# A change to a kernel

A Trainium2 kernel in Tile for eight cores. Each change is traced through the code before it is run; then its result is given, and at the end why.

## The inputs

From the reference program:

~~~python
kernel_name = 'mk_conv_seq_d2_conv_nchw128_r2_482877'
~~~

The reference program's inputs, by name, type and shape, before any split over the cores:

~~~text
x: bfloat16 [8, 64, 64, 64]
L0_conv_k_td: bfloat16 [9, 64, 64]
L0_conv_k_dt: bfloat16 [9, 64, 64]
L0_conv_k_lr: bfloat16 [9, 64, 64]
L0_conv_k_rl: bfloat16 [9, 64, 64]
L1_conv_gn1_w: bfloat16 [64]
L1_conv_gn1_b: bfloat16 [64]
L1_conv_w_qkv: bfloat16 [384, 64]
L1_conv_w_out: bfloat16 [64, 128]
L1_conv_gn2_w: bfloat16 [64]
L1_conv_gn2_b: bfloat16 [64]
~~~

## The kernel

This version passes the check below.

~~~python
import concourse.bass as bass
import concourse.tile as tile
from concourse import mybir
from concourse.replica_groups import get_cc_xor_peer_info
BF = mybir.dt.bfloat16
F32 = mybir.dt.float32
ALU = mybir.AluOpType
ACTF = mybir.ActivationFunctionType
def input_shard_spec():
    return {"x": (("core_a", "core_b", "hbm"), None, None, None)}
def kernel(tc, ins, outs):
    nc = tc.nc
    out = outs[0]
    x = ins["x"]
    kins = [ins["L0_conv_k_td"], ins["L0_conv_k_dt"], ins["L0_conv_k_lr"], ins["L0_conv_k_rl"]]
    g1w, g1b = ins["L1_conv_gn1_w"], ins["L1_conv_gn1_b"]
    g2w, g2b = ins["L1_conv_gn2_w"], ins["L1_conv_gn2_b"]
    wqkv, wout = ins["L1_conv_w_qkv"], ins["L1_conv_w_out"]
    with (
        tc.sbuf_pool(name="sb", bufs=1) as sb,
        tc.sbuf_pool(name="rot", bufs=3) as rot,
        tc.psum_pool(name="psA", bufs=3) as psA,
        tc.psum_pool(name="psT", bufs=1) as psT,
        tc.psum_pool(name="psO", bufs=1) as psO,
    ):
        W = [sb.tile([128, 5, 128], BF, name=f"W{i}") for i in range(4)]
        XR = sb.tile([128, 4098], BF, name="XR")
        xf = x[0].rearrange("c h w -> c (h w)")
        def load_w(i, eng):
            k = kins[i]
            nc.gpsimd.memset(W[i][:], 0.0)
            for pi in range(2):
                for po in range(2):
                    if pi == po:
                        src, d0, n = k[0:9:2], 0, 5
                    elif pi == 1:
                        src, d0, n = k[1:9:2], 0, 4
                    else:
                        src, d0, n = k[1:9:2], 1, 4
                    eng.dma_start(
                        out=W[i][64 * pi : 64 * pi + 64, d0 : d0 + n, 64 * po : 64 * po + 64],
                        in_=src.rearrange("t i o -> i t o"),
                    )
        nc.sync.dma_start(out=XR[0:64, 1 : 1 + 1024], in_=xf[:, 0:1024])
        nc.scalar.dma_start(out=XR[64:128, 0:1024], in_=xf[:, 0:1024])
        load_w(0, nc.sync)
        nc.sync.dma_start(out=XR[0:64, 1 + 1024 : 1 + 4096], in_=xf[:, 1024:4096])
        nc.scalar.dma_start(out=XR[64:128, 1024:4096], in_=xf[:, 1024:4096])
        for i in range(1, 4):
            load_w(i, nc.sync)
        WIN = sb.tile([128, 5, 128], BF, name="WIN")
        WO = sb.tile([64, 128], BF, name="WO")
        nc.gpsimd.memset(WIN[:], 0.0)
        nc.sync.dma_start(out=WIN[:, 0, 0:64], in_=wqkv[0:128, :])
        nc.sync.dma_start(out=WIN[:, 1, 64:128], in_=wqkv[0:128, :])
        nc.sync.dma_start(out=WIN[:, 2, 0:64], in_=wqkv[128:256, :])
        nc.sync.dma_start(out=WIN[:, 3, 64:128], in_=wqkv[128:256, :])
        nc.sync.dma_start(out=WIN[:, 4, 0:64], in_=wqkv[256:384, :])
        nc.sync.dma_start(out=WIN[:, 4, 64:128], in_=wqkv[256:384, :])
        nc.sync.dma_start(out=WO[:], in_=wout[:, :])
        GNP = sb.tile([128, 4], BF, name="GNP")
        for j, v in enumerate((g1w, g1b, g2w, g2b)):
            for e in range(2):
                nc.sync.dma_start(out=GNP[64 * e : 64 * e + 64, j : j + 1], in_=v.rearrange("(c o) -> c o", o=1))
        GN = sb.tile([128, 4], F32, name="GN")
        nc.gpsimd.tensor_copy(out=GN[:], in_=GNP[:])
        IDN = sb.tile([128, 128], BF, name="IDN")
        nc.gpsimd.memset(IDN[:], 1.0)
        nc.gpsimd.affine_select(out=IDN[:], in_=IDN[:], pattern=[[1, 128]], compare_op=ALU.is_equal,
                                fill=0.0, base=0, channel_multiplier=-1)
        HM = sb.tile([128, 4, 32], F32, name="HM")
        nc.gpsimd.memset(HM[:], 1.0)
        nc.gpsimd.affine_select(out=HM[:], in_=HM[:], pattern=[[-32, 4], [0, 32]], compare_op=ALU.is_ge,
                                fill=0.0, base=0, channel_multiplier=1)
        nc.gpsimd.affine_select(out=HM[:], in_=HM[:], pattern=[[32, 4], [0, 32]], compare_op=ALU.is_ge,
                                fill=0.0, base=31, channel_multiplier=-1)
        CB = sb.tile([128, 2, 32, 2], F32, name="CB")
        nc.gpsimd.memset(CB[:], 0.0)
        for base in (0, 64, -64):
            T = sb.tile([128, 2, 32, 2], F32, name=f"CBT{base+64}")
            nc.gpsimd.memset(T[:], 0.25)
            nc.gpsimd.affine_select(out=T[:], in_=T[:], pattern=[[-64, 2], [-2, 32], [0, 2]],
                                    compare_op=ALU.is_ge, fill=0.0, base=-base, channel_multiplier=1)
            nc.gpsimd.affine_select(out=T[:], in_=T[:], pattern=[[64, 2], [2, 32], [0, 2]],
                                    compare_op=ALU.is_ge, fill=0.0, base=1 + base, channel_multiplier=-1)
            nc.gpsimd.tensor_tensor(out=CB[:], in0=CB[:], in1=T[:], op=ALU.add)
        NH = sb.tile([128, 1], F32, name="NH")
        nc.gpsimd.memset(NH[:], -0.5)
        NEG1 = sb.tile([128, 1], F32, name="NEG1")
        nc.gpsimd.memset(NEG1[:], -1.0)
        C1 = sb.tile([128, 128], BF, name="C1")
        nc.gpsimd.memset(C1[:], 1.0 / 128)
        ON = sb.tile([128, 512], BF, name="ON")
        nc.gpsimd.memset(ON[:], 1.0)
        EPS = sb.tile([128, 64], BF, name="EPS")
        nc.gpsimd.memset(EPS[:], 1e-6)
        SEL2 = sb.tile([128, 32, 4, 32], BF, name="SEL2")
        nc.gpsimd.memset(SEL2[:], 1.0)
        nc.gpsimd.affine_select(out=SEL2[:], in_=SEL2[:], pattern=[[-4, 32], [-1, 4], [0, 32]],
                                compare_op=ALU.is_equal, fill=0.0, base=0, channel_multiplier=1)
        BIG = sb.tile([128, 33 * 128], BF, name="BIG")
        nc.gpsimd.memset(BIG[:], 0.0)
        SEL = sb.tile([128, 128], F32, name="SEL")
        nc.gpsimd.memset(SEL[:], 1.0)
        nc.gpsimd.affine_select(out=SEL[:], in_=SEL[:], pattern=[[0, 128]], compare_op=ALU.is_equal,
                                fill=0.0, base=-64, channel_multiplier=1)
        HM4 = HM[:, :, 0]
        XT = sb.tile([128, 16, 2, 128], BF, name="XT")
        nc.gpsimd.memset(XT[:, :, :, 64:128], 1.0)
        WT = sb.tile([128, 5, 128], BF, name="WT")
        WOT = sb.tile([128, 64], BF, name="WOT")
        for j in range(5):
            pt = psT.tile([128, 512], BF, name="pt")
            nc.tensor.transpose(pt[:, 0:128], WIN[:, j, :], IDN[:])
            nc.scalar.copy(out=WT[:, j, :], in_=pt[:, 0:128])
        pt = psT.tile([128, 512], BF, name="pt")
        nc.tensor.transpose(pt[:, 0:64], WO[:], IDN[0:64, 0:64])
        nc.scalar.copy(out=WOT[:], in_=pt[:, 0:64])
        Y1 = sb.tile([128, 64, 32], BF, name="Y1")
        Y2 = sb.tile([128, 64, 32], BF, name="Y2")
        C3 = sb.tile([128, 64, 32], BF, name="C3")
        Y3 = sb.tile([128, 64, 32], BF, name="Y3")
        Z = sb.tile([128, 64, 32], BF, name="Z")
        R = sb.tile([128, 2048], BF, name="R")
        xv = XR[:, 1:4097].rearrange("p (h w t) -> p h w t", w=32, t=2)
        def conv(Wt, src):
            p = psA.tile([128, 512], F32, name="a")
            for n, d in enumerate((0, -1, 1, -2, 2)):
                lo, hi = max(0, -d), 32 - max(0, d)
                nc.tensor.matmul(p[:, lo:hi], Wt[:, d + 2, :], src[:, lo + d : hi + d],
                                 start=(n == 0), stop=(n == 4))
            return p
        def step(Wt, prev, cur, new):
            p = conv(Wt, prev)
            nc.vector.scalar_tensor_tensor(out=new, in0=p[:, 0:32], scalar=0.0, in1=cur,
                                           op0=ALU.max, op1=ALU.add)
        nc.vector.tensor_copy(out=Y1[:, 0, :], in_=xv[:, 0, :, 0])
        for h in range(1, 64):
            step(W[0], Y1[:, h - 1, :], xv[:, h, :, 0], Y1[:, h, :])
        c3v = C3[:].rearrange("p (w t) h -> p w t h", t=2)
        def to_c3(src, h):
            hp, h2 = h % 2, h // 2
            for wp in range(2):
                eng = nc.scalar if wp == 0 else nc.gpsimd
                o = c3v[64 * hp : 64 * hp + 64, :, wp, h2]
                i = src[64 * wp : 64 * wp + 64, h, :]
                if wp == 0:
                    nc.scalar.copy(out=o, in_=i)
                else:
                    nc.gpsimd.tensor_copy(out=o, in_=i)
        to_c3(Y1, 63)
        prev = Y1[:, 63, :]
        for h in range(62, -1, -1):
            step(W[1], prev, Y1[:, h, :], Y2[:, h, :])
            prev = Y2[:, h, :]
            to_c3(Y2, h)
        prev = C3[:, 0, :]
        nc.scalar.copy(out=Y3[:, 0, :], in_=C3[:, 0, :])
        for w in range(1, 64):
            step(W[2], prev, C3[:, w, :], Y3[:, w, :])
            prev = Y3[:, w, :]
        rv = R[:].rearrange("p (h t w) -> p h t w", t=2, w=64)
        ST = sb.tile([128, 2, 16], F32, name="ST")
        def finish_cols(g):
            w0 = 4 * g
            for hp in range(2):
                for a in range(2):
                    o = rv[64 * a : 64 * a + 64, :, hp, w0 : w0 + 4]
                    i = Z[64 * hp : 64 * hp + 64, w0 : w0 + 4, 16 * a : 16 * a + 16].rearrange("p w h -> p h w")
                    nc.gpsimd.tensor_copy(out=o, in_=i)
            zz = Z[:, w0 : w0 + 4, :]
            j1 = rot.tile([128, 4, 32], BF, name="j1")
            j2 = rot.tile([128, 4, 32], BF, name="j2")
            nc.scalar.activation(out=j1[:], in_=zz, func=ACTF.Identity, accum_out=ST[:, 0, g : g + 1])
            nc.scalar.activation(out=j2[:], in_=zz, func=ACTF.Square, accum_out=ST[:, 1, g : g + 1])
            pt = psT.tile([128, 512], BF, name="pt")
            nc.tensor.transpose(pt[:, 0:128], zz.rearrange("p w h -> p (w h)"), IDN[:])
            nc.scalar.copy(out=XT[:, g, :, 0:64], in_=pt[:, 0:128].rearrange("p (e c) -> p e c", e=2))
        nc.scalar.copy(out=Z[:, 63, :], in_=Y3[:, 63, :])
        prev = Y3[:, 63, :]
        for w in range(62, -1, -1):
            step(W[3], prev, Y3[:, w, :], Z[:, w, :])
            prev = Z[:, w, :]
            if w % 4 == 0:
                finish_cols(w // 4)
        def gn_affine(S, n, wcol, bcol, nm):
            pg = psA.tile([128, 512], F32, name="a")
            nc.tensor.matmul(pg[:, 0:2], CB[:].rearrange("p a g t -> p (a g t)"), S, start=True, stop=True)
            m = sb.tile([128, 2], F32, name=nm + "m")
            nc.vector.tensor_scalar(out=m[:], in0=pg[:, 0:2], scalar1=1.0 / n, scalar2=None, op0=ALU.mult)
            v = sb.tile([128, 4], F32, name=nm + "v")
            nc.vector.tensor_tensor(out=v[:, 0:1], in0=m[:, 0:1], in1=m[:, 0:1], op=ALU.mult)
            nc.vector.tensor_tensor(out=v[:, 0:1], in0=m[:, 1:2], in1=v[:, 0:1], op=ALU.subtract)
            nc.vector.tensor_scalar(out=v[:, 3:4], in0=v[:, 0:1], scalar1=1e-5, scalar2=None, op0=ALU.add)
            nc.gpsimd.tensor_tensor(out=v[:, 1:2], in0=v[:, 3:4], in1=NH[:], op=ALU.pow)
            st = sb.tile([128, 2], F32, name=nm + "st")
            nc.vector.tensor_tensor(out=st[:, 0:1], in0=v[:, 1:2], in1=GN[:, wcol : wcol + 1], op=ALU.mult)
            nc.vector.tensor_tensor(out=v[:, 2:3], in0=m[:, 0:1], in1=st[:, 0:1], op=ALU.mult)
            nc.vector.tensor_tensor(out=st[:, 1:2], in0=GN[:, bcol : bcol + 1], in1=v[:, 2:3], op=ALU.subtract)
            return st
        S1 = sb.tile([128, 2], F32, name="S1")
        nc.vector.reduce_sum(S1[:], ST[:], axis=mybir.AxisListType.X)
        st1 = gn_affine(S1[:], 2048.0, 0, 1, "g1")
        XNZ = sb.tile([128, 2048], BF, name="XNZ")
        XNR = sb.tile([128, 2048], BF, name="XNR")
        zf = Z[:].rearrange("p w h -> p (w h)")
        nc.vector.tensor_scalar(out=XNZ[:], in0=zf, scalar1=st1[:, 0:1], scalar2=st1[:, 1:2], op0=ALU.mult, op1=ALU.add)
        nc.vector.tensor_scalar(out=XNR[:], in0=R[:], scalar1=st1[:, 0:1], scalar2=st1[:, 1:2], op0=ALU.mult, op1=ALU.add)
        s2 = sb.tile([128, 1], F32, name="s2")
        nc.scalar.copy(out=s2[0:64, :], in_=st1[0:64, 0:1])
        nc.scalar.copy(out=s2[64:128, :], in_=st1[64:128, 1:2])
        WV = sb.tile([128, 128], F32, name="WV")
        nc.gpsimd.tensor_scalar(out=WV[:], in0=WT[:, 4, :], scalar1=s2[:, 0:1], scalar2=None, op0=ALU.mult)
        def elu1(p, dst):
            e = rot.tile([128, 512], BF, name="e")
            nc.scalar.activation(out=e[:], in_=p[:], func=ACTF.Exp, bias=NEG1[:, 0:1])
            nc.vector.scalar_tensor_tensor(out=dst, in0=e[:], scalar=1.0, in1=p[:], op0=ALU.min, op1=ALU.max)
        KT = sb.tile([128, 8, 512], BF, name="KT")
        Q = sb.tile([128, 8, 512], BF, name="Q")
        pG = psT.tile([128, 512], F32, name="pt")
        wk = WT[:, 2:4, :].rearrange("p a b -> p (a b)")
        for j in range(8):
            p = psA.tile([128, 512], F32, name="a")
            nc.tensor.matmul(p[:], C1[:], ON[:], start=True, stop=False, skip_group_check=True)
            for u in range(2):
                c = 2 * j + u
                nc.tensor.matmul(p[:, 256 * u : 256 * u + 256], XNZ[:, 128 * c : 128 * c + 128],
                                 wk, start=False, stop=(u == 1), skip_group_check=True)
            elu1(p, KT[:, j, :])
            for u in range(2):
                for e in range(2):
                    nc.tensor.matmul(pG[:, 0:128], XT[:, 2 * j + u, e, :], KT[:, j, 256 * u + 128 * e : 256 * u + 128 * e + 128],
                                     start=(j == 0 and u == 0 and e == 0), stop=(j == 7 and u == 1 and e == 1))
        for j in range(8):
            e, b = j % 2, j // 2
            p = psA.tile([128, 512], F32, name="a")
            nc.tensor.matmul(p[:], C1[:], ON[:], start=True, stop=False)
            nc.tensor.matmul(p[:], WT[:, e, :], XNR[:, 512 * b : 512 * b + 512], start=False, stop=True)
            elu1(p, Q[:, j, :])
        GS = sb.tile([128, 128], F32, name="GS")
        nc.vector.tensor_copy(out=GS[:], in_=pG[:, 0:128])
        hm = HM[:].rearrange("p a b -> p (a b)")
        pk = psA.tile([128, 512], F32, name="a")
        nc.tensor.matmul(pk[:, 0:128], WV[:], GS[:], start=True, stop=True)
        nc.tensor.matmul(pk[:, 128:132], GS[:], SEL[:, 0:4], start=True, stop=True, skip_group_check=True)
        nc.vector.tensor_tensor(out=BIG[:, 0 : 132 * 32].rearrange("p (s q) -> p s q", q=132)[:, :, 0:4],
                                in0=pk[:, 128:132].unsqueeze(1).broadcast_to([128, 32, 4]),
                                in1=HM4.unsqueeze(1).broadcast_to([128, 32, 4]), op=ALU.mult)
        KV = sb.tile([128, 128], BF, name="KV")
        nc.vector.tensor_tensor(out=KV[:], in0=pk[:, 0:128], in1=hm, op=ALU.mult)
        M = sb.tile([128, 2, 128], BF, name="M")
        nc.gpsimd.memset(M[:], 0.0)
        pm = psA.tile([128, 512], F32, name="a")
        nc.tensor.matmul(pm[:, 0:64], KV[:], WOT[:], start=True, stop=True)
        nc.scalar.copy(out=M[:, 0, 0:64], in_=pm[:, 0:64])
        nc.scalar.copy(out=M[:, 1, 64:128], in_=pm[:, 0:64])
        ST2 = sb.tile([128, 2, 4], F32, name="ST2")
        PO = []
        RC = sb.tile([128, 2, 64], BF, name="RC")
        for half in range(2):
            pq = psA.tile([128, 512], F32, name="a")
            nc.tensor.matmul(pq[:, 0:64], C1[:], EPS[:], start=True, stop=False)
            for s in range(32):
                nc.tensor.matmul(pq[:, 0:64], BIG[:, 128 * s : 128 * s + 128],
                                 Q[:, 4 * half + s // 8, 64 * (s % 8) : 64 * (s % 8) + 64],
                                 start=False, stop=(s == 31))
            with nc.allow_low_precision(reason="bf16 operand of a matmul"):
                nc.vector.reciprocal(out=RC[:, half], in_=pq[:, 0:64])
            for b in range(2 * half, 2 * half + 2):
                po = psO.tile([128, 512], F32, name=f"o{b}")
                PO.append(po)
                for e in range(2):
                    j = 2 * b + e
                    p = psA.tile([128, 512], F32, name="a")
                    for u in range(8):
                        nc.tensor.matmul(p[:, 64 * u : 64 * u + 64],
                                         SEL2[:, 8 * (j % 4) + u].rearrange("p h d -> p (h d)"), RC[:, half],
                                         start=(u == 0), stop=True, skip_group_check=True)
                    qn = rot.tile([128, 512], BF, name="qn")
                    nc.vector.tensor_tensor(out=qn[:], in0=Q[:, j, :], in1=p[:], op=ALU.mult)
                    nc.tensor.matmul(po[:], M[:, e, :], qn[:], start=(e == 0), stop=(e == 1))
                j1 = rot.tile([128, 512], BF, name="s1")
                j2 = rot.tile([128, 512], BF, name="s2")
                nc.scalar.activation(out=j1[:], in_=po[:], func=ACTF.Identity, accum_out=ST2[:, 0, b : b + 1])
                nc.scalar.activation(out=j2[:], in_=po[:], func=ACTF.Square, accum_out=ST2[:, 1, b : b + 1])
        S2 = sb.tile([128, 2], F32, name="S2")
        nc.vector.reduce_sum(S2[:], ST2[:], axis=mybir.AxisListType.X)
        st2 = gn_affine(S2[:], 2048.0, 2, 3, "g2")
        F = sb.tile([128, 2048], BF, name="F")
        for b in range(4):
            r = R[:, 512 * b : 512 * b + 512]
            f = F[:, 512 * b : 512 * b + 512]
            t = rot.tile([128, 512], BF, name="ft")
            if b % 2 == 0:
                nc.scalar.activation(out=t[:], in_=PO[b][:], func=ACTF.Identity, bias=st2[:, 1:2], scale=st2[:, 0:1])
                nc.vector.tensor_tensor(out=f, in0=t[:], in1=r, op=ALU.add)
            else:
                nc.vector.scalar_tensor_tensor(out=t[:], in0=PO[b][:], scalar=st2[:, 0:1], in1=r, op0=ALU.mult, op1=ALU.add)
                nc.vector.tensor_scalar(out=f, in0=t[:], scalar1=st2[:, 1:2], scalar2=None, op0=ALU.add)
        ALL = sb.tile([128, 8, 2048], BF, name="ALL")
        ov = out.rearrange("b c (a h) w -> b a c (h w)", a=2)
        ET = mybir.EngineType
        def store(b, src):
            for a, eng in ((0, nc.sync), (1, nc.scalar)):
                eng.dma_start(out=ov[b, a], in_=src[64 * a : 64 * a + 64])
        with tc.collective(replica_groups=[list(range(8))], shared_outs=[ALL[:]], sems=7) as cc:
            for arm in tc.SwitchCoreId([ET.Pool, ET.SP, ET.Activation], n=128):
                r = arm.logical % 8
                base = arm.logical - r
                if r == 0:
                    cc.wait_entry_barrier(synchronizes=[ALL[:]])
                    store(0, F[:])
                    for q in range(1, 8):
                        info = get_cc_xor_peer_info(base + q, q)
                        n = bin(info.peer_dma_mask).count("1")
                        cc.wait_inc(cc.sems[q - 1], n, acquire=[ALL[:, q, :]])
                        store(q, ALL[:, q, :])
                else:
                    info = get_cc_xor_peer_info(arm.logical, r)
                    cc.remote_dma(ALL[:, r, :], F[:], remote_sem=cc.sems[r - 1], pid=info.peer_pid,
                                  routing_id=info.peer_routing_id, dma_engine_mask=info.peer_dma_mask)
~~~

## The check

Each version is built for the chip and then run in the instruction-level simulator with its race detector on. The run must end, and the outputs must be finite and agree with the reference within bounds. A version can fail by a data race, a semaphore race, a deadlock, NaN or inf, wrong values, a read of memory that it has not written, or a refusal by the build. The simulator fills memory that was never written with NaN and refuses most reads of bytes that still belong to an earlier tile. Tile gives a tile its slot at its first write; tiles of one tag take their slots in the order in which the code first writes them, while other ready work may be reordered; a deadlock over slots is found when the kernel is built. The race detector takes semaphore waits and drains, with what follows from them, as order. Queue order serves between TensorE's matmuls and transposes, except in the row-tile case below; on another engine it does not order a compute instruction's write after an earlier compute instruction's read, whatever the distance. It also counts as data races, when nothing orders them, two engines on one PSUM bank and 32-partition quadrant, reads included; two matmuls from different row tiles of one tiling mode into one bank and quadrant; and two Pool instructions in which different Q7 cores both read or both write the same 16 partitions, the cores being counted from each operand's start partition. A wait on an engine's compute instruction covers its earlier compute instructions. Most reads of SBUF or PSUM bytes last written under another tensor's name are refused, padding included.

## Change 1, to the kernel above

~~~diff
--- before.py
+++ after.py
@@ -16,6 +16,7 @@
     g1w, g1b = ins["L1_conv_gn1_w"], ins["L1_conv_gn1_b"]
     g2w, g2b = ins["L1_conv_gn2_w"], ins["L1_conv_gn2_b"]
     wqkv, wout = ins["L1_conv_w_qkv"], ins["L1_conv_w_out"]
+    PE = mybir.EngineType.PE
     with (
         tc.sbuf_pool(name="sb", bufs=1) as sb,
         tc.sbuf_pool(name="rot", bufs=3) as rot,
@@ -26,28 +27,20 @@
         W = [sb.tile([128, 5, 128], BF, name=f"W{i}") for i in range(4)]
         XR = sb.tile([128, 4098], BF, name="XR")
         xf = x[0].rearrange("c h w -> c (h w)")
-        def load_w(i, eng):
-            k = kins[i]
-            nc.gpsimd.memset(W[i][:], 0.0)
-            for pi in range(2):
-                for po in range(2):
-                    if pi == po:
-                        src, d0, n = k[0:9:2], 0, 5
-                    elif pi == 1:
-                        src, d0, n = k[1:9:2], 0, 4
-                    else:
-                        src, d0, n = k[1:9:2], 1, 4
-                    eng.dma_start(
-                        out=W[i][64 * pi : 64 * pi + 64, d0 : d0 + n, 64 * po : 64 * po + 64],
-                        in_=src.rearrange("t i o -> i t o"),
-                    )
-        nc.sync.dma_start(out=XR[0:64, 1 : 1 + 1024], in_=xf[:, 0:1024])
-        nc.scalar.dma_start(out=XR[64:128, 0:1024], in_=xf[:, 0:1024])
-        load_w(0, nc.sync)
-        nc.sync.dma_start(out=XR[0:64, 1 + 1024 : 1 + 4096], in_=xf[:, 1024:4096])
-        nc.scalar.dma_start(out=XR[64:128, 1024:4096], in_=xf[:, 1024:4096])
+        def load_w(i):
+            k = kins[i].rearrange("t i o -> i t o")
+            wv = W[i][:].rearrange("p d (q o) -> p (d q) o", q=2)
+            nc.vector.memset(wv[0:64, 9, :], 0.0)
+            nc.vector.memset(wv[64:128, 0, :], 0.0)
+            nc.sync.dma_start(out=wv[0:64, 0:9, :], in_=k)
+            nc.scalar.dma_start(out=wv[64:128, 1:10, :], in_=k)
+        load_w(0)
+        nc.sync.dma_start(out=XR[0:64, 0:512], in_=xf[:, 0:512])
+        nc.scalar.dma_start(out=XR[64:128, 1 : 1 + 512], in_=xf[:, 0:512])
+        nc.sync.dma_start(out=XR[0:64, 512:4096], in_=xf[:, 512:4096])
+        nc.scalar.dma_start(out=XR[64:128, 1 + 512 : 1 + 4096], in_=xf[:, 512:4096])
         for i in range(1, 4):
-            load_w(i, nc.sync)
+            load_w(i)
         WIN = sb.tile([128, 5, 128], BF, name="WIN")
         WO = sb.tile([64, 128], BF, name="WO")
         nc.gpsimd.memset(WIN[:], 0.0)
@@ -109,13 +102,14 @@
         nc.gpsimd.memset(XT[:, :, :, 64:128], 1.0)
         WT = sb.tile([128, 5, 128], BF, name="WT")
         WOT = sb.tile([128, 64], BF, name="WOT")
-        for j in range(5):
+        def wt_transpose(j):
             pt = psT.tile([128, 512], BF, name="pt")
-            nc.tensor.transpose(pt[:, 0:128], WIN[:, j, :], IDN[:])
-            nc.scalar.copy(out=WT[:, j, :], in_=pt[:, 0:128])
-        pt = psT.tile([128, 512], BF, name="pt")
-        nc.tensor.transpose(pt[:, 0:64], WO[:], IDN[0:64, 0:64])
-        nc.scalar.copy(out=WOT[:], in_=pt[:, 0:64])
+            if j < 5:
+                nc.tensor.transpose(pt[:, 0:128], WIN[:, j, :], IDN[:])
+                nc.scalar.copy(out=WT[:, j, :], in_=pt[:, 0:128])
+            else:
+                nc.tensor.transpose(pt[:, 0:64], WO[:], IDN[0:64, 0:64])
+                nc.scalar.copy(out=WOT[:], in_=pt[:, 0:64])
         Y1 = sb.tile([128, 64, 32], BF, name="Y1")
         Y2 = sb.tile([128, 64, 32], BF, name="Y2")
         C3 = sb.tile([128, 64, 32], BF, name="C3")
@@ -129,60 +123,72 @@
                 lo, hi = max(0, -d), 32 - max(0, d)
                 nc.tensor.matmul(p[:, lo:hi], Wt[:, d + 2, :], src[:, lo + d : hi + d],
                                  start=(n == 0), stop=(n == 4))
+            f = psO.tile([128, 512], F32, name="o3")
+            nc.tensor.matmul(f[:, 0:400], Wt[:, 0, :], XR[:, 0:400], start=True, stop=True)
             return p
         def step(Wt, prev, cur, new):
             p = conv(Wt, prev)
             nc.vector.scalar_tensor_tensor(out=new, in0=p[:, 0:32], scalar=0.0, in1=cur,
                                            op0=ALU.max, op1=ALU.add)
-        nc.vector.tensor_copy(out=Y1[:, 0, :], in_=xv[:, 0, :, 0])
-        for h in range(1, 64):
-            step(W[0], Y1[:, h - 1, :], xv[:, h, :, 0], Y1[:, h, :])
         c3v = C3[:].rearrange("p (w t) h -> p w t h", t=2)
         def to_c3(src, h):
             hp, h2 = h % 2, h // 2
             for wp in range(2):
-                eng = nc.scalar if wp == 0 else nc.gpsimd
-                o = c3v[64 * hp : 64 * hp + 64, :, wp, h2]
-                i = src[64 * wp : 64 * wp + 64, h, :]
+                o = c3v[64 - 64 * hp : 128 - 64 * hp, :, wp, h2]
+                i = src[64 - 64 * wp : 128 - 64 * wp, h, :]
                 if wp == 0:
                     nc.scalar.copy(out=o, in_=i)
                 else:
                     nc.gpsimd.tensor_copy(out=o, in_=i)
-        to_c3(Y1, 63)
-        prev = Y1[:, 63, :]
-        for h in range(62, -1, -1):
-            step(W[1], prev, Y1[:, h, :], Y2[:, h, :])
-            prev = Y2[:, h, :]
-            to_c3(Y2, h)
-        prev = C3[:, 0, :]
-        nc.scalar.copy(out=Y3[:, 0, :], in_=C3[:, 0, :])
-        for w in range(1, 64):
-            step(W[2], prev, C3[:, w, :], Y3[:, w, :])
-            prev = Y3[:, w, :]
         rv = R[:].rearrange("p (h t w) -> p h t w", t=2, w=64)
-        ST = sb.tile([128, 2, 16], F32, name="ST")
-        def finish_cols(g):
-            w0 = 4 * g
+        NST = 17
+        ST = sb.tile([128, 2, NST], F32, name="ST")
+        def finish_cols(w0, n, g):
             for hp in range(2):
                 for a in range(2):
-                    o = rv[64 * a : 64 * a + 64, :, hp, w0 : w0 + 4]
-                    i = Z[64 * hp : 64 * hp + 64, w0 : w0 + 4, 16 * a : 16 * a + 16].rearrange("p w h -> p h w")
+                    o = rv[64 * a : 64 * a + 64, :, hp, w0 : w0 + n]
+                    i = Z[64 - 64 * hp : 128 - 64 * hp, w0 : w0 + n, 16 * a : 16 * a + 16].rearrange("p w h -> p h w")
                     nc.gpsimd.tensor_copy(out=o, in_=i)
-            zz = Z[:, w0 : w0 + 4, :]
+            zz = Z[:, w0 : w0 + n, :]
             j1 = rot.tile([128, 4, 32], BF, name="j1")
             j2 = rot.tile([128, 4, 32], BF, name="j2")
-            nc.scalar.activation(out=j1[:], in_=zz, func=ACTF.Identity, accum_out=ST[:, 0, g : g + 1])
-            nc.scalar.activation(out=j2[:], in_=zz, func=ACTF.Square, accum_out=ST[:, 1, g : g + 1])
-            pt = psT.tile([128, 512], BF, name="pt")
-            nc.tensor.transpose(pt[:, 0:128], zz.rearrange("p w h -> p (w h)"), IDN[:])
+            nc.scalar.activation(out=j1[:, 0:n], in_=zz, func=ACTF.Identity, accum_out=ST[:, 0, g : g + 1])
+            nc.scalar.activation(out=j2[:, 0:n], in_=zz, func=ACTF.Square, accum_out=ST[:, 1, g : g + 1])
+        def to_tokens(g):
+            pt = psO.tile([128, 512], BF, name=f"o{g%2}")
+            nc.tensor.transpose(pt[:, 0:128], Z[:, 4 * g : 4 * g + 4, :].rearrange("p w h -> p (w h)"), IDN[:])
             nc.scalar.copy(out=XT[:, g, :, 0:64], in_=pt[:, 0:128].rearrange("p (e c) -> p e c", e=2))
-        nc.scalar.copy(out=Z[:, 63, :], in_=Y3[:, 63, :])
-        prev = Y3[:, 63, :]
-        for w in range(62, -1, -1):
-            step(W[3], prev, Y3[:, w, :], Z[:, w, :])
-            prev = Z[:, w, :]
-            if w % 4 == 0:
-                finish_cols(w // 4)
+        with tc.manual_schedule(engines={PE}):
+            step(W[0], xv[:, 0, :, 0], xv[:, 1, :, 0], Y1[:, 1, :])
+            for h in range(2, 64):
+                step(W[0], Y1[:, h - 1, :], xv[:, h, :, 0], Y1[:, h, :])
+                if h >= 40 and h % 4 == 0:
+                    wt_transpose((h - 40) // 4)
+            nc.gpsimd.tensor_copy(out=Y1[:, 0, :], in_=xv[:, 0, :, 0])
+            to_c3(Y1, 63)
+            prev = Y1[:, 63, :]
+            for h in range(62, -1, -1):
+                step(W[1], prev, Y1[:, h, :], Y2[:, h, :])
+                prev = Y2[:, h, :]
+                to_c3(Y2, h)
+            prev = C3[:, 0, :]
+            nc.gpsimd.tensor_copy(out=Y3[:, 0, :], in_=C3[:, 0, :])
+            for w in range(1, 64):
+                step(W[2], prev, C3[:, w, :], Y3[:, w, :])
+                prev = Y3[:, w, :]
+            nc.scalar.copy(out=Z[:, 63, :], in_=Y3[:, 63, :])
+            prev = Y3[:, 63, :]
+            for w in range(62, -1, -1):
+                step(W[3], prev, Y3[:, w, :], Z[:, w, :])
+                prev = Z[:, w, :]
+                if w % 4 == 0 and w > 0:
+                    finish_cols(w, 4, w // 4)
+                if w == 1:
+                    finish_cols(1, 3, 16)
+                if w % 4 == 2 and w < 60:
+                    to_tokens(w // 4 + 1)
+            finish_cols(0, 1, 0)
+            to_tokens(0)
         def gn_affine(S, n, wcol, bcol, nm):
             pg = psA.tile([128, 512], F32, name="a")
             nc.tensor.matmul(pg[:, 0:2], CB[:].rearrange("p a g t -> p (a g t)"), S, start=True, stop=True)
~~~

### Trace

1. Hunks in order.
 - `PE` names an engine type.
 - `load_w` now fills each W through `wv`, a [128, 10, 64] view, with two Vector memsets and two DMAs. The XR loads swap halves: low partitions at columns 0..4095, high partitions at 1..4096.
 - The six weight transposes become `wt_transpose(j)`, tag `pt`.
 - `conv` gains a sixth matmul into psO tag `o3`, reading `XR[:, 0:400]`.
 - `to_c3` and the R copies swap halves. ST grows to 17 columns.
 - `to_tokens` uses psO tags `o0`/`o1`.
 - The scans move inside `tc.manual_schedule(engines={PE})`. Copies of row 0 of Y1 and Y3 move to Pool.

2. Weights: do the ten slots hold the right taps? Slot s = 2d+q. With the swapped load, `xv = XR[:, 1:4097]` gives low partitions x[2w+1] (odd) and high partitions x[2w] (even) at t=0.
 - Low input, q=0: slot 2d holds k[2d]. The offset is 2(d-2), so tap 2d is right.
 - Low input, q=1 (even output): k[2d+1]. The offset is 2(d-2)+1, so tap 2d+1 is right. Slot 9 has no tap and `nc.vector.memset(wv[0:64, 9, :], 0.0)` clears it.
 - High input: slot s holds k[s-1]. For q=0 that is k[2d-1], at offset 2(d-2)-1, right; for q=1 it is k[2d]. Slot 0 is cleared.
 
 Every byte of W is written: low slots 0..8 and 9, high slots 1..9 and 0. Memset and DMA regions are disjoint, so their order does not matter.

3. XR: which bytes are written? Low half: `XR[0:64, 0:512]` and `XR[0:64, 512:4096]`, columns 0..4095. High half: `XR[64:128, 1 : 1 + 512]` and `XR[64:128, 1 + 512 : 1 + 4096]`, columns 1..4096. Unwritten are low 4096, low 4097, high 4097 and high column 0. No memset of XR is printed, and XR is a tile of its own in a pool with bufs=1, so no other name supplies those bytes.
 Scan reads: `xv[:, h, :, 0]` touches column 1+64h+2w. First trip h=0 or 1: columns 1..63 and 65..127. Middle h=32: 2049..2111. Last h=63: 4033..4095. All are written in both halves, so the real data path is sound.

4. The added matmul: `nc.tensor.matmul(f[:, 0:400], Wt[:, 0, :], XR[:, 0:400], start=True, stop=True)`. Does it read only written bytes? The moving operand spans all 128 partitions, columns 0..399. Low half 0..399 is covered by the first load. High half 1..399 is covered, but `XR[64:128, 0]` is not: the high load starts at column 1. So 64 bf16 elements that no instruction writes enter the array on the first `conv` call, the h=1 step, and on each of the other 251 calls.
 Does anything soften this? The contraction runs over all 128 partitions, and even a zero weight times NaN is NaN, so f column 0 is affected in every output partition. The result f is never read, so the poison stays out of `out`. The read itself still occurs, on every schedule.

5. Does f damage the real accumulation? f has its own tag `o3`. psA has 3 banks, psT 1, psO tags o0..o3 4: 8 in all, exactly the eight banks. A [128, 512] F32 tile is one bank. `start=True` clears the written-bits of the `o3` bank only, so p is unharmed. Only TensorE touches f, and the Trainium skill states that matmuls start and complete in program order. The later `po` for b=3 uses the same slot, opening with `start=(e == 0)`.

6. Transposes: h = 40, 44, 48, 52, 56, 60 gives j = 0..5, so all five WT columns and WOT are written before WV, wk and the WOT matmul. Tag `pt` rotates through one slot, each released after its ScalarE copy, and pG comes later in code. With PE in code order, each transpose waits on a copy whose producer sits earlier on PE, so no slot cycle appears.

7. Token transposes: w=58 gives g=15, when Z 60..63 exist (63 from the ScalarE copy). Middle w=30: g=8, Z 32..35 done. Last w=2: g=1, Z 4..7 done; then `to_tokens(0)` follows the loop. All 16 groups are written. Tags o0/o1 alternate, then serve `po` for b=0,1 after the last copy; slot size is the maximum, one bank either way.

8. Statistics: `finish_cols(w, 4, w // 4)` for w=60..4 gives g=15..1 and columns 4..63. `finish_cols(1, 3, 16)` covers 1..3 at w=1, when Z 1, 2, 3 are written. `finish_cols(0, 1, 0)` covers column 0. ST indices 0..16 are each written once and sum to all 64 columns; j1 and j2 are not read.

9. Half swap downstream: in `to_c3`, hp=0 goes to partitions 64..127 and wp=0 comes from 64..127, so even rows and columns sit high, as W[2] and W[3] need. R takes `Z[64 - 64 * hp : 128 - 64 * hp]`, which restores row parity. The GN parameters are duplicated per half and CB adds both halves. The e index pairs low half with `WT[:, 2]` in KT and in XT alike, so the sum over both is unchanged.

10. Moved copies: Y1 row 0 is written by Pool and first read in the W[1] step at h=0. The h=1 step reads xv directly with equal values. The Pool copy of `C3[:, 0, :]` reads column 0, which is t=0 and so written by ScalarE only; Tile's waits on the tile's accessors order it. No pair of Pool writes to common bytes arises here.

11. Weighing. Layout, taps, slots, order and statistics hold. The one fault is in step 4: the filler starts at column 0, and the swapped load leaves column 0 of the high half unwritten. It is met on the first scan step on every schedule. NaN would appear on the way in f, but the defect met first is the read of never-written memory. The forecast is failure by that read.

Verdict before the run: it reads memory that it has not written, or goes out of bounds (chance of passing: 6 in 100).

### Result

The version read memory that it had not written, or went out of bounds.

~~~text
concourse.bass_interp.WorkerFailure: Worker process crashed during simulation: 1 (exit code 1), 2 (exit code 1), 3 (exit code 1), 4 (exit code 1), 5 (exit code 1), 6 (exit code 1), 7 (exit code 1), 8 (exit code 1)
Worker 1 raised RuntimeError: Attempt to read data for sbuf tensor XR_113 (id: 10) accessed memory that's partially uninitialized
(The other workers' errors are in this exception's `raised`, and on stderr.)
~~~

## Trying a fix

Step 4 found this fault. The message's XR_113 is the tile `XR`, partially uninitialized: the added matmul reads `XR[:, 0:400]`, whose column 0 in partitions 64..127 no load writes. A repair can keep that operand inside columns written in both halves, 1..4095; starting the 400 columns at 1 does so.

~~~diff
--- before.py
+++ after.py
@@ -125,5 +125,5 @@
                                  start=(n == 0), stop=(n == 4))
             f = psO.tile([128, 512], F32, name="o3")
-            nc.tensor.matmul(f[:, 0:400], Wt[:, 0, :], XR[:, 0:400], start=True, stop=True)
+            nc.tensor.matmul(f[:, 0:400], Wt[:, 0, :], XR[:, 1:401], start=True, stop=True)
             return p
         def step(Wt, prev, cur, new):
~~~

Columns 1..400 are written in both halves by the first pair of XR loads, so the read is of written bytes, and the width of 400 is unchanged. The result stays unread in its own bank. No space is added. The remaining risk is a fault hidden so far: a slot cycle under the fixed TensorE order, a Pool race in the moved copies, or a wrong value. The trace found the layout sound, which outweighs these. Chance of passing: 85 in 100.

The patched version passed the check.

The run confirms that column 0 of the high half was the fault: with `XR[:, 1:401]` the version passes in the simulator, though the patched version was not run on a chip. The patch cures the read, adds no order and keeps all 400 filler columns, so it gives up no part of the change. A memset of `XR[64:128, 0:1]` before the first `conv` is another place to mend, at the price of one more instruction.

## Why change 1 failed

The deciding rule is the check's: an ordinary matmul's read of memory that the version has not written fails, whether or not its result is used.

Before the change `conv` did not read XR at all. XR was read only through `xv`, by the copy of row 0 and as `cur` in the first scan's `step` calls, and the t=0 columns of `xv` run from 1 to 4095. Both halves were written there. Column 0 of the low half was unwritten then, as column 0 of the high half is now, but no instruction read it.

On a chip only the checker's objection is lost. Each moving column produces its own output column, so stale bits reach only column 0 of f, which nothing reads. Its bank is later reopened by `start=(e == 0)`, which the Trainium skill's PSUM page says overwrites. Not run.

The trace in hindsight. The forecast was right. Step 4 decided it, using step 3's list of unwritten columns. Its counts hold: 63 calls in each of four scans make 252, so the first plus 251 others, and 64 elements each. Step 5's eight banks and step 6's j = 0 to 5 also recount correctly. The patched version, differing only in the filler's columns, passed the simulator; that settles the open doubts over slots, order and values in steps 2 and 6 to 10 as far as the check goes. No second fault showed.

To carry over. When a change adds a read, such as a dummy matmul, over a tile whose partition halves are loaded at different columns, compare the operand's first and last column with the written range of each half separately, even if the result is never read.
